# A change to a kernel

A Trainium2 kernel in raw Bass. Each change is traced through the code before it is run; then its result is given, and at the end why.

## The inputs

The reference program's inputs, by name, type and shape:

~~~text
dense_ctx: float32 [1024, 16]
ids: int32 [1024, 32]
tbl_0: float32 [125000, 64]
tbl_1: float32 [1000, 64]
tbl_2: float32 [125000, 64]
tbl_3: float32 [12500, 64]
tbl_4: float32 [125000, 64]
tbl_5: float32 [12500, 64]
tbl_6: float32 [1250, 64]
tbl_7: float32 [1000, 64]
tbl_8: float32 [12500, 64]
tbl_9: float32 [1000, 64]
tbl_10: float32 [12500, 64]
tbl_11: float32 [1000, 64]
tbl_12: float32 [12500, 64]
tbl_13: float32 [1250, 64]
tbl_14: float32 [1250, 64]
tbl_15: float32 [12500, 64]
tbl_16: float32 [12500, 64]
tbl_17: float32 [1000, 64]
tbl_18: float32 [12500, 64]
tbl_19: float32 [1250, 64]
tbl_20: float32 [1250, 64]
tbl_21: float32 [1000, 64]
tbl_22: float32 [1250, 64]
tbl_23: float32 [1250, 64]
tbl_24: float32 [1250, 64]
tbl_25: float32 [1250, 64]
tbl_26: float32 [1000, 64]
tbl_27: float32 [1000, 64]
tbl_28: float32 [1000, 64]
tbl_29: float32 [1000, 64]
tbl_30: float32 [1000, 64]
tbl_31: float32 [1000, 64]
W_top1: float32 [512, 512]
b_top1: float32 [512]
W_top2: float32 [512, 256]
b_top2: float32 [256]
W_top3: float32 [256, 1]
L0_rec_W: float32 [496, 64, 64]
~~~

## The kernel

This version passes the check below.

~~~python
import concourse.bass as bass
from concourse import mybir
from contextlib import ExitStack
FP32 = mybir.dt.float32
INT32 = mybir.dt.int32
ALU = mybir.AluOpType
ACT = mybir.ActivationFunctionType
BATCH, FIELDS, DIM, DENSE = 1024, 32, 64, 16
PAIRS = FIELDS * (FIELDS - 1) // 2
HID1, HID2 = 512, 256
PART = 128
HALF = 512
HALVES = BATCH // HALF
TILES = HALF // PART
LEVELS = FIELDS // 2
KT = 4
STEPS = [(m, mp) for m in reversed(range(LEVELS)) for mp in range(m, LEVELS)]
NS = len(STEPS)
COL = {step: PART * n for n, step in enumerate(STEPS)}
BLOCKS = []
for n, (m, mp) in enumerate(STEPS):
    BLOCKS += [(n, 0)] if mp == m else [(n, 0), (n, 1)]
GROUP = 4
GROUPS = len(BLOCKS) // GROUP
GROUPS_PER_KT = GROUPS // KT
LAG = 2
LRING, PRING, XRING = 3, 5, 4
LAST_BLOCK_OF_STEP = {s: b for b, (s, _) in enumerate(BLOCKS)}
def pair_row(i, j):
    return i * (2 * FIELDS - i - 1) // 2 + j - i - 1
def groups_after(s):
    done = s - LAG
    return [g for g in range(GROUPS) if BLOCKS[GROUP * g + GROUP - 1][0] == done]
def groups_left():
    return [g for g in range(GROUPS) if BLOCKS[GROUP * g + GROUP - 1][0] > NS - 1 - LAG]
def transposes_after(m, mp):
    return mp == max(m, LEVELS - 2)
def place(block):
    g = block // GROUP
    return g // GROUPS_PER_KT, 32 * (block % GROUP) + 2 * (g % GROUPS_PER_KT)
def top1_runs():
    runs = {}
    singles = []
    for b, (s, side) in enumerate(BLOCKS):
        m, mp = STEPS[s]
        kt, part = place(b)
        if m == mp:
            singles.append((kt, part + 1, pair_row(2 * m, 2 * m + 1), 0))
            continue
        runs.setdefault((2 * m + side, kt, b % GROUP), []).append((part, pair_row(2 * m + side, 2 * mp)))
    out = []
    for (_, kt, _), rows in runs.items():
        at = 0
        for n in range(1, len(rows) + 1):
            if n == len(rows) or rows[n][0] != rows[n - 1][0] + 2 or rows[n][1] != rows[n - 1][1] + 4:
                out.append((kt, *rows[at], n - at))
                at = n
    return out + singles
def build(nc, dense_ctx, ids, tables, W_top1, b_top1, W_top2, b_top2, W_top3, W, y):
    ctx = ExitStack()
    with ctx:
        def sb(name, shape, dt=FP32):
            return ctx.enter_context(nc.sbuf_tensor(name, shape, dt))
        def sem(name):
            return ctx.enter_context(nc.semaphore(name))
        ids_sb = sb("ids_sb", [PART, BATCH // PART, FIELDS], INT32)
        dense_sb = sb("dense_sb", [PART, BATCH // PART, DENSE])
        rows = sb("rows", [PART, XRING, TILES, 2 * DIM])
        xT = sb("xT", [PART, HALVES, LEVELS, HALF])
        Wsb = sb("Wsb", [PART, NS * PART])
        prod = sb("prod", [PART, PRING, 2, HALF])
        w1 = sb("w1", [PART, KT, HID1])
        w1d = sb("w1d", [DENSE, HID1])
        w2 = sb("w2", [PART, HID1 // PART, HID2])
        w3 = sb("w3", [PART, HID2 // PART])
        b1 = sb("b1", [PART, HID1 // PART])
        b2 = sb("b2", [PART, HID2 // PART])
        zT = sb("zT", [PART, KT, HALF])
        denseT = sb("denseT", [DENSE, HALVES, HALF])
        h1T = sb("h1T", [PART, HID1 // PART, HALF])
        h2T = sb("h2T", [PART, HID2 // PART, HALF])
        ysb = sb("ysb", [1, HALVES, HALF])
        ident = sb("ident", [PART, PART])
        pick = sb("pick", [PART, 62])
        left = ctx.enter_context(nc.psum_tensor("left", [PART, LRING, 2, HALF], FP32))
        zacc = ctx.enter_context(nc.psum_tensor("zacc", [PART, HALF], FP32))
        xps = ctx.enter_context(nc.psum_tensor("xps", [PART, HALF], FP32))
        ids_in = sem("ids_in")
        dense_in = sem("dense_in")
        consts_in = sem("consts_in")
        w1_in = sem("w1_in")
        w1_zeroed = sem("w1_zeroed")
        w_zeroed = sem("w_zeroed")
        w_in = [sem(f"w_in{m}") for m in range(LEVELS)]
        rows_in = [sem(f"rows_in{r}") for r in range(XRING)]
        ident_zeroed = sem("ident_zeroed")
        ident_made = sem("ident_made")
        pick_zeroed = sem("pick_zeroed")
        pick_made = sem("pick_made")
        x_transposed = sem("x_transposed")
        x_ready = sem("x_ready")
        dense_transposed = sem("dense_transposed")
        dense_ready = sem("dense_ready")
        left_ready = sem("left_ready")
        prod_ready = sem("prod_ready")
        groups_summed = sem("groups_summed")
        z_ready = sem("z_ready")
        h1_summed = sem("h1_summed")
        h1_ready = sem("h1_ready")
        h2_summed = sem("h2_summed")
        h2_ready = sem("h2_ready")
        y_summed = sem("y_summed")
        y_ready = sem("y_ready")
        y_out = sem("y_out")
        runs = top1_runs()
        block = ctx.enter_context(nc.Block())
        @block.sync
        def _(sp):
            sp.dma_start(ids_sb[:, :, :], ids.rearrange("(t p) f -> p t f", p=PART)).then_inc(ids_in, 16)
            sp.dma_start(dense_sb[:, :, :], dense_ctx.rearrange("(t p) k -> p t k", p=PART)).then_inc(dense_in, 16)
            for m in reversed(range(LEVELS)):
                col = COL[(m, m)]
                for side in range(2):
                    i = 2 * m + side
                    n = FIELDS - 1 - i
                    if n == 0:
                        continue
                    at = col + (DIM if side == 0 else PART)
                    sp.dma_start(
                        Wsb[DIM * side:DIM * side + DIM, at:at + n * DIM].rearrange("d (p e) -> d p e", e=DIM),
                        W[pair_row(i, i + 1):pair_row(i, i + 1) + n, :, :].rearrange("p d e -> d p e"),
                    ).then_inc(w_in[m], 16)
            sp.wait_ge(w1_zeroed, 1)
            for kt, part, row, n in runs:
                if n == 0:
                    dst, src = w1[part:part + 1, kt, :], W_top1[row:row + 1, :]
                    sp.dma_start(dst, src).then_inc(w1_in, 16)
                else:
                    for two in range(2):
                        src = W_top1[row + two:row + two + 4 * (n - 1) + 1:4, :]
                        dst = w1[part + two:part + two + 2 * (n - 1) + 1:2, kt, :]
                        sp.dma_start(dst, src).then_inc(w1_in, 16)
            sp.dma_start(w1d[:, :], W_top1[PAIRS:PAIRS + DENSE, :]).then_inc(consts_in, 16)
            sp.dma_start(w2[:, :, :], W_top2.rearrange("(k p) n -> p k n", p=PART)).then_inc(consts_in, 16)
            sp.dma_start(w3[:, :], W_top3.rearrange("(k p) n -> p (k n)", p=PART),
                         allow_slow_non_contiguous=True).then_inc(consts_in, 16)
            sp.dma_start(b1[:, :], b_top1.rearrange("(k p) -> p k", p=PART),
                         allow_slow_non_contiguous=True).then_inc(consts_in, 16)
            sp.dma_start(b2[:, :], b_top2.rearrange("(k p) -> p k", p=PART),
                         allow_slow_non_contiguous=True).then_inc(consts_in, 16)
            for h in range(HALVES):
                sp.wait_ge(y_ready, h + 1)
                sp.dma_start(y[HALF * h:HALF * h + HALF, :].rearrange("b n -> n b"), ysb[0:1, h, :]).then_inc(y_out, 16)
            sp.wait_ge(y_out, 16 * HALVES)
        @block.gpsimd
        def _(pool):
            nc.gpsimd.memset(ident[:, :], 0.0).then_inc(ident_zeroed, 1)
            pool.wait_ge(ident_zeroed, 1)
            nc.gpsimd.affine_select(out=ident[:, :], in_=ident[:, :], compare_op=ALU.not_equal, fill=1.0,
                                    base=0, pattern=[[-1, PART]], channel_multiplier=1).then_inc(ident_made, 1)
            pool.wait_ge(ids_in, 16)
            for h in range(HALVES):
                for m in reversed(range(LEVELS)):
                    n = LEVELS * h + LEVELS - 1 - m
                    if n >= XRING:
                        pool.wait_ge(x_transposed, n - XRING + 1)
                    for t in range(TILES):
                        for side in range(2):
                            f = 2 * m + side
                            nc.gpsimd.indirect_dma_start(
                                rows[:, n % XRING, t, DIM * side:DIM * side + DIM], None, tables[f][:, :],
                                bass.IndirectOffsetOnAxis(ap=ids_sb[:, TILES * h + t, f:f + 1], axis=0),
                            ).then_inc(rows_in[n % XRING], 16)
        @block.tensor
        def _(pe):
            def transpose_level(n):
                pe.wait_ge(rows_in[n % XRING], 16 * 2 * TILES * (n // XRING + 1))
                if n == 0:
                    pe.wait_ge(ident_made, 1)
                    pe.wait_ge(dense_ready, HALVES)
                else:
                    pe.wait_ge(x_ready, n)
                for t in range(TILES):
                    last = nc.tensor.transpose(xps[:, PART * t:PART * t + PART], rows[:, n % XRING, t, :], ident[:, :])
                last.then_inc(x_transposed, 1)
            def sum_group(h, g):
                part, k = g // GROUPS_PER_KT, g % GROUPS_PER_KT
                pe.wait_ge(prod_ready, NS * h + BLOCKS[GROUP * g + GROUP - 1][0] + 1)
                if k == 0 and KT * h + part > 0:
                    pe.wait_ge(z_ready, KT * h + part)
                for q in range(GROUP):
                    s, side = BLOCKS[GROUP * g + q]
                    last = nc.tensor.matmul(zacc[32 * q:32 * q + 32, :], pick[:, 30 - 2 * k:62 - 2 * k],
                                            prod[:, (NS * h + s) % PRING, side, :],
                                            start=(k == 0), stop=(k == GROUPS_PER_KT - 1), skip_group_check=True)
                last.then_inc(groups_summed, 1)
            pe.wait_ge(ident_made, 1)
            pe.wait_ge(dense_in, 16)
            for h in range(HALVES):
                if h:
                    pe.wait_ge(dense_ready, h)
                for t in range(TILES):
                    last = nc.tensor.transpose(xps[0:DENSE, PART * t:PART * t + PART],
                                               dense_sb[:, TILES * h + t, :], ident[:, :])
                last.then_inc(dense_transposed, 1)
            transpose_level(0)
            pe.wait_ge(w_zeroed, 1)
            pe.wait_ge(pick_made, 2)
            for h in range(HALVES):
                for s, (m, mp) in enumerate(STEPS):
                    at = NS * h + s
                    if mp == m:
                        pe.wait_ge(x_ready, LEVELS * h + LEVELS - m)
                        if h == 0:
                            pe.wait_ge(w_in[m], 16 if m == LEVELS - 1 else 32)
                    if at >= LRING:
                        pe.wait_ge(prod_ready, at - LRING + 1)
                    if h and s < LRING:
                        pe.wait_ge(h2_ready, 2 * h)
                        pe.wait_ge(y_ready, h)
                    col = COL[(m, mp)]
                    for side in range(1 if mp == m else 2):
                        half = slice(DIM * side, DIM * side + DIM)
                        last = nc.tensor.matmul(left[:, at % LRING, side, :], Wsb[half, col:col + PART],
                                                xT[half, h, m, :], start=True, stop=True)
                    last.then_inc(left_ready, 1)
                    if transposes_after(m, mp) and LEVELS * h + LEVELS - m < LEVELS * HALVES:
                        transpose_level(LEVELS * h + LEVELS - m)
                    for g in groups_after(s):
                        sum_group(h, g)
                for g in groups_left():
                    sum_group(h, g)
                pe.wait_ge(prod_ready, NS * (h + 1))
                pe.wait_ge(z_ready, KT * (h + 1))
                if h == 0:
                    pe.wait_ge(w1_in, 16 * sum(2 if n else 1 for *_, n in runs))
                    pe.wait_ge(consts_in, 16 * 5)
                for o in range(HID1 // PART):
                    cols = slice(PART * o, PART * o + PART)
                    for k in range(KT):
                        nc.tensor.matmul(left[:, o // 2, o % 2, :], w1[:, k, cols], zT[:, k, :],
                                         start=(k == 0), stop=False)
                    nc.tensor.matmul(left[:, o // 2, o % 2, :], w1d[:, cols], denseT[:, h, :],
                                     start=False, stop=True).then_inc(h1_summed, 1)
                for o in range(HID2 // PART):
                    for k in range(HID1 // PART):
                        if o == 0:
                            pe.wait_ge(h1_ready, HID1 // PART * h + k + 1)
                        last = nc.tensor.matmul(left[:, 2, o, :], w2[:, k, PART * o:PART * o + PART], h1T[:, k, :],
                                                start=(k == 0), stop=(k == HID1 // PART - 1))
                    last.then_inc(h2_summed, 1)
                for k in range(HID2 // PART):
                    pe.wait_ge(h2_ready, HID2 // PART * h + k + 1)
                    last = nc.tensor.matmul(left[0:1, 0, 0, :], w3[:, k:k + 1], h2T[:, k, :],
                                            start=(k == 0), stop=(k == HID2 // PART - 1))
                last.then_inc(y_summed, 1)
        @block.vector
        def _(dve):
            nc.vector.memset(pick[:, :], 0.0).then_inc(pick_zeroed, 1)
            for m in range(LEVELS):
                last = nc.vector.memset(Wsb[0:DIM, COL[(m, m)]:COL[(m, m)] + DIM], 0.0)
            last.then_inc(w_zeroed, 1)
            nc.vector.memset(w1[:, :, :], 0.0).then_inc(w1_zeroed, 1)
            dve.wait_ge(pick_zeroed, 1)
            nc.vector.memset(pick[0:DIM, 30:31], 1.0).then_inc(pick_made, 1)
            nc.vector.memset(pick[DIM:PART, 31:32], 1.0).then_inc(pick_made, 1)
            for h in range(HALVES):
                for s, (m, mp) in enumerate(STEPS):
                    at = NS * h + s
                    dve.wait_ge(left_ready, at + 1)
                    if at >= PRING:
                        old = at - PRING
                        g = LAST_BLOCK_OF_STEP[old % NS] // GROUP
                        dve.wait_ge(groups_summed, GROUPS * (old // NS) + g + 1)
                    sides = 1 if mp == m else 2
                    xj = xT[:, h, mp, :].unsqueeze(1).broadcast_to([PART, sides, HALF])
                    nc.vector.tensor_tensor(prod[:, at % PRING, 0:sides, :], left[:, at % LRING, 0:sides, :],
                                            xj, ALU.mult).then_inc(prod_ready, 1)
        @block.scalar
        def _(act):
            for h in range(HALVES):
                act.wait_ge(dense_transposed, h + 1)
                nc.scalar.copy(denseT[:, h, :], xps[0:DENSE, :]).then_inc(dense_ready, 1)
            def copy_level(n):
                act.wait_ge(x_transposed, n + 1)
                nc.scalar.copy(xT[:, n // LEVELS, LEVELS - 1 - n % LEVELS, :], xps[:, :]).then_inc(x_ready, 1)
            def copy_part(h, g):
                if g % GROUPS_PER_KT == GROUPS_PER_KT - 1:
                    part = g // GROUPS_PER_KT
                    act.wait_ge(groups_summed, GROUPS * h + g + 1)
                    if h:
                        act.wait_ge(h1_summed, HID1 // PART * h)
                    nc.scalar.copy(zT[:, part, :], zacc[:, :]).then_inc(z_ready, 1)
            copy_level(0)
            for h in range(HALVES):
                for s, (m, mp) in enumerate(STEPS):
                    if transposes_after(m, mp) and LEVELS * h + LEVELS - m < LEVELS * HALVES:
                        copy_level(LEVELS * h + LEVELS - m)
                    for g in groups_after(s):
                        copy_part(h, g)
                for g in groups_left():
                    copy_part(h, g)
                act.wait_ge(consts_in, 16 * 5)
                for o in range(HID1 // PART):
                    act.wait_ge(h1_summed, HID1 // PART * h + o + 1)
                    if h:
                        act.wait_ge(h2_summed, HID2 // PART * h)
                    nc.scalar.activation(h1T[:, o, :], left[:, o // 2, o % 2, :], ACT.Relu,
                                         bias=b1[:, o:o + 1]).then_inc(h1_ready, 1)
                for o in range(HID2 // PART):
                    act.wait_ge(h2_summed, HID2 // PART * h + o + 1)
                    if h:
                        act.wait_ge(y_summed, h)
                    nc.scalar.activation(h2T[:, o, :], left[:, 2, o, :], ACT.Relu,
                                         bias=b2[:, o:o + 1]).then_inc(h2_ready, 1)
                act.wait_ge(y_summed, h + 1)
                nc.scalar.copy(ysb[0:1, h, :], left[0:1, 0, 0, :]).then_inc(y_ready, 1)
TABLES = [f"tbl_{f}" for f in range(FIELDS)]
INPUTS = ["dense_ctx", "ids", *TABLES, "W_top1", "b_top1", "W_top2", "b_top2", "W_top3", "L0_rec_W"]
def kernel(**inputs):
    import numpy as np
    import concourse.bacc as bacc
    from concourse.bass_utils import run_bass_kernel_spmd
    nc = bacc.Bacc("TRN2", target_bir_lowering=False, num_devices=1)
    arrays, aps = {}, {}
    for name in INPUTS:
        a = np.ascontiguousarray(inputs[name])
        arrays[f"in_{name}"] = a
        aps[name] = nc.dram_tensor(f"in_{name}", a.shape, mybir.dt.from_np(a.dtype), kind="ExternalInput").ap()
    y = nc.dram_tensor("out_y", (BATCH, 1), FP32, kind="ExternalOutput").ap()
    build(nc, aps["dense_ctx"], aps["ids"], [aps[t] for t in TABLES], aps["W_top1"], aps["b_top1"],
          aps["W_top2"], aps["b_top2"], aps["W_top3"], aps["L0_rec_W"], y)
    r = run_bass_kernel_spmd(nc, [arrays], core_ids=[0])
    return r.results[0]["out_y"]
~~~

## The check

Each version is built for the chip and then run in the instruction-level simulator with its race detector on. The run must end, and the outputs must be finite and agree with the reference within bounds. A version can fail by a data race, a semaphore race, a deadlock, NaN or inf, wrong values, a read of memory that it has not written, or a refusal by the build. The simulator fills memory that was never written with NaN and refuses most reads of bytes that still belong to an earlier tile.

## Change 1, to the kernel above

~~~diff
--- before.py
+++ after.py
@@ -5,57 +5,64 @@
 INT32 = mybir.dt.int32
 ALU = mybir.AluOpType
 ACT = mybir.ActivationFunctionType
+FP32R = mybir.dt.float32r
 BATCH, FIELDS, DIM, DENSE = 1024, 32, 64, 16
 PAIRS = FIELDS * (FIELDS - 1) // 2
 HID1, HID2 = 512, 256
 PART = 128
 HALF = 512
 HALVES = BATCH // HALF
-TILES = HALF // PART
+TILES = BATCH // PART
 LEVELS = FIELDS // 2
 KT = 4
-STEPS = [(m, mp) for m in reversed(range(LEVELS)) for mp in range(m, LEVELS)]
-NS = len(STEPS)
-COL = {step: PART * n for n, step in enumerate(STEPS)}
-BLOCKS = []
-for n, (m, mp) in enumerate(STEPS):
-    BLOCKS += [(n, 0)] if mp == m else [(n, 0), (n, 1)]
+O1, O2 = HID1 // PART, HID2 // PART
+TURNS = [[(i, m) for m in range((i + 1) // 2, LEVELS)] for i in reversed(range(FIELDS))]
+FIRST = [sum(len(t) for t in TURNS[:n]) for n in range(FIELDS + 1)]
+BLOCKS = [b for t in TURNS for b in t]
+NB = len(BLOCKS)
 GROUP = 4
-GROUPS = len(BLOCKS) // GROUP
+GROUPS = NB // GROUP
 GROUPS_PER_KT = GROUPS // KT
+CHUNK = 4
 LAG = 2
-LRING, PRING, XRING = 3, 5, 4
-LAST_BLOCK_OF_STEP = {s: b for b, (s, _) in enumerate(BLOCKS)}
+AHEAD = 4
+LRING, PRING, ROWRING, XRING, RAWRING = 3, 5, 5, 3, 3
 def pair_row(i, j):
     return i * (2 * FIELDS - i - 1) // 2 + j - i - 1
-def groups_after(s):
-    done = s - LAG
-    return [g for g in range(GROUPS) if BLOCKS[GROUP * g + GROUP - 1][0] == done]
+def chunks(n):
+    return (len(TURNS[n]) + CHUNK - 1) // CHUNK
+CHUNKS_BEFORE = [sum(chunks(k) for k in range(n)) for n in range(FIELDS + 1)]
+def prepares_after(n, k):
+    return n + 1 < FIELDS and k == max(0, len(TURNS[n]) - AHEAD)
+def ring_uses():
+    u, of_field, of_block = 2, [0, 1], []
+    for n, turn in enumerate(TURNS):
+        for k in range(len(turn)):
+            of_block.append(u)
+            u += 1
+            if prepares_after(n, k) and n + 1 > 1:
+                of_field.append(u)
+                u += 1
+    return of_field, of_block, u
+FIELD_USE, BLOCK_USE, TOP_USE = ring_uses()
+USER = {**{u: ("field", n) for n, u in enumerate(FIELD_USE)}, **{u: ("block", b) for b, u in enumerate(BLOCK_USE)}}
+def group_after(b):
+    done = b - LAG
+    return done // GROUP if done >= 0 and done % GROUP == GROUP - 1 else None
 def groups_left():
-    return [g for g in range(GROUPS) if BLOCKS[GROUP * g + GROUP - 1][0] > NS - 1 - LAG]
-def transposes_after(m, mp):
-    return mp == max(m, LEVELS - 2)
-def place(block):
-    g = block // GROUP
-    return g // GROUPS_PER_KT, 32 * (block % GROUP) + 2 * (g % GROUPS_PER_KT)
-def top1_runs():
+    return [g for g in range(GROUPS) if GROUP * g + GROUP - 1 + LAG >= NB]
+def place(b):
+    g = b // GROUP
+    return g // GROUPS_PER_KT, 32 * (b % GROUP) + 2 * (g % GROUPS_PER_KT)
+def top1_runs(n):
     runs = {}
-    singles = []
-    for b, (s, side) in enumerate(BLOCKS):
-        m, mp = STEPS[s]
-        kt, part = place(b)
-        if m == mp:
-            singles.append((kt, part + 1, pair_row(2 * m, 2 * m + 1), 0))
-            continue
-        runs.setdefault((2 * m + side, kt, b % GROUP), []).append((part, pair_row(2 * m + side, 2 * mp)))
-    out = []
-    for (_, kt, _), rows in runs.items():
-        at = 0
-        for n in range(1, len(rows) + 1):
-            if n == len(rows) or rows[n][0] != rows[n - 1][0] + 2 or rows[n][1] != rows[n - 1][1] + 4:
-                out.append((kt, *rows[at], n - at))
-                at = n
-    return out + singles
+    for b in range(FIRST[n], FIRST[n + 1]):
+        i, m = BLOCKS[b]
+        part, at = place(b)
+        for two in range(2):
+            if 2 * m + two > i:
+                runs.setdefault((part, b % GROUP, two), []).append((at + two, pair_row(i, 2 * m + two)))
+    return [(part, *rows[0], len(rows)) for (part, _, _), rows in runs.items()]
 def build(nc, dense_ctx, ids, tables, W_top1, b_top1, W_top2, b_top2, W_top3, W, y):
     ctx = ExitStack()
     with ctx:
@@ -63,41 +70,46 @@
             return ctx.enter_context(nc.sbuf_tensor(name, shape, dt))
         def sem(name):
             return ctx.enter_context(nc.semaphore(name))
-        ids_sb = sb("ids_sb", [PART, BATCH // PART, FIELDS], INT32)
-        dense_sb = sb("dense_sb", [PART, BATCH // PART, DENSE])
-        rows = sb("rows", [PART, XRING, TILES, 2 * DIM])
-        xT = sb("xT", [PART, HALVES, LEVELS, HALF])
-        Wsb = sb("Wsb", [PART, NS * PART])
-        prod = sb("prod", [PART, PRING, 2, HALF])
+        ids_sb = sb("ids_sb", [PART, TILES, FIELDS], INT32)
+        dense_sb = sb("dense_sb", [PART, TILES, DENSE])
+        rows = sb("rows", [PART, ROWRING, TILES, 2, DIM])
+        xT = sb("xT", [PART, LEVELS, BATCH])
+        xsplit = sb("xsplit", [PART, XRING, 2, BATCH], FP32R)
+        wraw = sb("wraw", [PART, RAWRING, LEVELS * PART])
+        wsplit = sb("wsplit", [PART, 2, LEVELS * PART], FP32R)
+        prod = sb("prod", [PART, PRING, BATCH])
         w1 = sb("w1", [PART, KT, HID1])
         w1d = sb("w1d", [DENSE, HID1])
-        w2 = sb("w2", [PART, HID1 // PART, HID2])
-        w3 = sb("w3", [PART, HID2 // PART])
-        b1 = sb("b1", [PART, HID1 // PART])
-        b2 = sb("b2", [PART, HID2 // PART])
-        zT = sb("zT", [PART, KT, HALF])
-        denseT = sb("denseT", [DENSE, HALVES, HALF])
-        h1T = sb("h1T", [PART, HID1 // PART, HALF])
-        h2T = sb("h2T", [PART, HID2 // PART, HALF])
-        ysb = sb("ysb", [1, HALVES, HALF])
+        w2 = sb("w2", [PART, O1, HID2])
+        w3 = sb("w3", [PART, O2])
+        b1 = sb("b1", [PART, O1])
+        b2 = sb("b2", [PART, O2])
+        zT = sb("zT", [PART, KT, BATCH])
+        denseT = sb("denseT", [DENSE, BATCH])
         ident = sb("ident", [PART, PART])
         pick = sb("pick", [PART, 62])
-        left = ctx.enter_context(nc.psum_tensor("left", [PART, LRING, 2, HALF], FP32))
-        zacc = ctx.enter_context(nc.psum_tensor("zacc", [PART, HALF], FP32))
-        xps = ctx.enter_context(nc.psum_tensor("xps", [PART, HALF], FP32))
+        h1T, h2T = xT[:, 0:O1, :], xT[:, O1:O1 + O2, :]
+        ysb = xT[0:1, O1 + O2, :]
+        ring = ctx.enter_context(nc.psum_tensor("ring", [PART, LRING, HALVES, HALF], FP32))
+        zacc = ctx.enter_context(nc.psum_tensor("zacc", [PART, HALVES, HALF], FP32))
         ids_in = sem("ids_in")
         dense_in = sem("dense_in")
         consts_in = sem("consts_in")
         w1_in = sem("w1_in")
         w1_zeroed = sem("w1_zeroed")
-        w_zeroed = sem("w_zeroed")
-        w_in = [sem(f"w_in{m}") for m in range(LEVELS)]
-        rows_in = [sem(f"rows_in{r}") for r in range(XRING)]
+        pads_zeroed = sem("pads_zeroed")
+        w_in = [sem(f"w_in{r}") for r in range(RAWRING)]
+        w_high = sem("w_high")
+        w_low = sem("w_low")
+        rows_in = [sem(f"rows_in{r}") for r in range(ROWRING)]
         ident_zeroed = sem("ident_zeroed")
         ident_made = sem("ident_made")
         pick_zeroed = sem("pick_zeroed")
         pick_made = sem("pick_made")
+        rows_twice = sem("rows_twice")
         x_transposed = sem("x_transposed")
+        x_high = sem("x_high")
+        x_low = sem("x_low")
         x_ready = sem("x_ready")
         dense_transposed = sem("dense_transposed")
         dense_ready = sem("dense_ready")
@@ -112,34 +124,27 @@
         y_summed = sem("y_summed")
         y_ready = sem("y_ready")
         y_out = sem("y_out")
-        runs = top1_runs()
+        W1_DMAS = sum(len(top1_runs(n)) for n in range(FIELDS))
         block = ctx.enter_context(nc.Block())
         @block.sync
         def _(sp):
             sp.dma_start(ids_sb[:, :, :], ids.rearrange("(t p) f -> p t f", p=PART)).then_inc(ids_in, 16)
-            sp.dma_start(dense_sb[:, :, :], dense_ctx.rearrange("(t p) k -> p t k", p=PART)).then_inc(dense_in, 16)
-            for m in reversed(range(LEVELS)):
-                col = COL[(m, m)]
-                for side in range(2):
-                    i = 2 * m + side
-                    n = FIELDS - 1 - i
-                    if n == 0:
-                        continue
-                    at = col + (DIM if side == 0 else PART)
+            for n in range(1, FIELDS):
+                i = FIELDS - 1 - n
+                at = DIM * (1 - i % 2)
+                if n - RAWRING >= 1:
+                    sp.wait_ge(w_low, CHUNKS_BEFORE[n - RAWRING + 1])
+                for two in range(2):
                     sp.dma_start(
-                        Wsb[DIM * side:DIM * side + DIM, at:at + n * DIM].rearrange("d (p e) -> d p e", e=DIM),
+                        wraw[DIM * two:DIM * two + DIM, n % RAWRING, at:at + n * DIM].rearrange("d (p e) -> d p e", e=DIM),
                         W[pair_row(i, i + 1):pair_row(i, i + 1) + n, :, :].rearrange("p d e -> d p e"),
-                    ).then_inc(w_in[m], 16)
-            sp.wait_ge(w1_zeroed, 1)
-            for kt, part, row, n in runs:
-                if n == 0:
-                    dst, src = w1[part:part + 1, kt, :], W_top1[row:row + 1, :]
-                    sp.dma_start(dst, src).then_inc(w1_in, 16)
-                else:
-                    for two in range(2):
-                        src = W_top1[row + two:row + two + 4 * (n - 1) + 1:4, :]
-                        dst = w1[part + two:part + two + 2 * (n - 1) + 1:2, kt, :]
-                        sp.dma_start(dst, src).then_inc(w1_in, 16)
+                    ).then_inc(w_in[n % RAWRING], 16)
+                if n == 1:
+                    sp.dma_start(dense_sb[:, :, :], dense_ctx.rearrange("(t p) k -> p t k", p=PART)).then_inc(dense_in, 16)
+                    sp.wait_ge(w1_zeroed, 1)
+                for part, partition, row, count in top1_runs(n):
+                    sp.dma_start(w1[partition:partition + 2 * (count - 1) + 1:2, part, :],
+                                 W_top1[row:row + 2 * GROUP * (count - 1) + 1:2 * GROUP, :]).then_inc(w1_in, 16)
             sp.dma_start(w1d[:, :], W_top1[PAIRS:PAIRS + DENSE, :]).then_inc(consts_in, 16)
             sp.dma_start(w2[:, :, :], W_top2.rearrange("(k p) n -> p k n", p=PART)).then_inc(consts_in, 16)
             sp.dma_start(w3[:, :], W_top3.rearrange("(k p) n -> p (k n)", p=PART),
@@ -148,10 +153,9 @@
                          allow_slow_non_contiguous=True).then_inc(consts_in, 16)
             sp.dma_start(b2[:, :], b_top2.rearrange("(k p) -> p k", p=PART),
                          allow_slow_non_contiguous=True).then_inc(consts_in, 16)
-            for h in range(HALVES):
-                sp.wait_ge(y_ready, h + 1)
-                sp.dma_start(y[HALF * h:HALF * h + HALF, :].rearrange("b n -> n b"), ysb[0:1, h, :]).then_inc(y_out, 16)
-            sp.wait_ge(y_out, 16 * HALVES)
+            sp.wait_ge(y_ready, 1)
+            sp.dma_start(y.rearrange("b n -> n b"), ysb).then_inc(y_out, 16)
+            sp.wait_ge(y_out, 16)
         @block.gpsimd
         def _(pool):
             nc.gpsimd.memset(ident[:, :], 0.0).then_inc(ident_zeroed, 1)
@@ -159,162 +163,204 @@
             nc.gpsimd.affine_select(out=ident[:, :], in_=ident[:, :], compare_op=ALU.not_equal, fill=1.0,
                                     base=0, pattern=[[-1, PART]], channel_multiplier=1).then_inc(ident_made, 1)
             pool.wait_ge(ids_in, 16)
-            for h in range(HALVES):
-                for m in reversed(range(LEVELS)):
-                    n = LEVELS * h + LEVELS - 1 - m
-                    if n >= XRING:
-                        pool.wait_ge(x_transposed, n - XRING + 1)
-                    for t in range(TILES):
-                        for side in range(2):
-                            f = 2 * m + side
-                            nc.gpsimd.indirect_dma_start(
-                                rows[:, n % XRING, t, DIM * side:DIM * side + DIM], None, tables[f][:, :],
-                                bass.IndirectOffsetOnAxis(ap=ids_sb[:, TILES * h + t, f:f + 1], axis=0),
-                            ).then_inc(rows_in[n % XRING], 16)
+            for n in range(FIELDS):
+                f = FIELDS - 1 - n
+                if n >= ROWRING:
+                    pool.wait_ge(x_transposed, n - ROWRING + 1)
+                for t in range(TILES):
+                    nc.gpsimd.indirect_dma_start(
+                        rows[:, n % ROWRING, t, 0, :], None, tables[f][:, :],
+                        bass.IndirectOffsetOnAxis(ap=ids_sb[:, t, f:f + 1], axis=0),
+                    ).then_inc(rows_in[n % ROWRING], 16)
         @block.tensor
         def _(pe):
-            def transpose_level(n):
-                pe.wait_ge(rows_in[n % XRING], 16 * 2 * TILES * (n // XRING + 1))
-                if n == 0:
-                    pe.wait_ge(ident_made, 1)
-                    pe.wait_ge(dense_ready, HALVES)
+            def wait_ring(u):
+                if u < LRING:
+                    return
+                kind, k = USER[u - LRING]
+                if kind == "block":
+                    pe.wait_ge(prod_ready, k + 1)
                 else:
-                    pe.wait_ge(x_ready, n)
+                    pe.wait_ge(x_low, k + 1)
+                    pe.wait_ge(x_ready, k + 1)
+            def transpose_field(n):
+                u = FIELD_USE[n]
+                pe.wait_ge(rows_twice, n + 1)
+                wait_ring(u)
                 for t in range(TILES):
-                    last = nc.tensor.transpose(xps[:, PART * t:PART * t + PART], rows[:, n % XRING, t, :], ident[:, :])
+                    at = PART * (t % (TILES // HALVES))
+                    last = nc.tensor.transpose(ring[:, u % LRING, t // (TILES // HALVES), at:at + PART],
+                                               rows[:, n % ROWRING, t, :, :].rearrange("p a d -> p (a d)"), ident[:, :])
                 last.then_inc(x_transposed, 1)
-            def sum_group(h, g):
+            def sum_group(g):
                 part, k = g // GROUPS_PER_KT, g % GROUPS_PER_KT
-                pe.wait_ge(prod_ready, NS * h + BLOCKS[GROUP * g + GROUP - 1][0] + 1)
-                if k == 0 and KT * h + part > 0:
-                    pe.wait_ge(z_ready, KT * h + part)
-                for q in range(GROUP):
-                    s, side = BLOCKS[GROUP * g + q]
-                    last = nc.tensor.matmul(zacc[32 * q:32 * q + 32, :], pick[:, 30 - 2 * k:62 - 2 * k],
-                                            prod[:, (NS * h + s) % PRING, side, :],
-                                            start=(k == 0), stop=(k == GROUPS_PER_KT - 1), skip_group_check=True)
+                pe.wait_ge(prod_ready, GROUP * g + GROUP)
+                if k == 0 and part > 0:
+                    pe.wait_ge(z_ready, part)
+                for h in range(HALVES):
+                    for q in range(GROUP):
+                        last = nc.tensor.matmul(zacc[32 * q:32 * q + 32, h, :], pick[:, 30 - 2 * k:62 - 2 * k],
+                                                prod[:, (GROUP * g + q) % PRING, HALF * h:HALF * h + HALF],
+                                                start=(k == 0), stop=(k == GROUPS_PER_KT - 1), skip_group_check=True)
                 last.then_inc(groups_summed, 1)
             pe.wait_ge(ident_made, 1)
             pe.wait_ge(dense_in, 16)
-            for h in range(HALVES):
-                if h:
-                    pe.wait_ge(dense_ready, h)
-                for t in range(TILES):
-                    last = nc.tensor.transpose(xps[0:DENSE, PART * t:PART * t + PART],
-                                               dense_sb[:, TILES * h + t, :], ident[:, :])
-                last.then_inc(dense_transposed, 1)
-            transpose_level(0)
-            pe.wait_ge(w_zeroed, 1)
+            for t in range(TILES):
+                at = PART * (t % (TILES // HALVES))
+                last = nc.tensor.transpose(zacc[0:DENSE, t // (TILES // HALVES), at:at + PART], dense_sb[:, t, :], ident[:, :])
+            last.then_inc(dense_transposed, 1)
+            transpose_field(0)
+            transpose_field(1)
+            pe.wait_ge(dense_ready, 1)
+            pe.wait_ge(pads_zeroed, 1)
             pe.wait_ge(pick_made, 2)
-            for h in range(HALVES):
-                for s, (m, mp) in enumerate(STEPS):
-                    at = NS * h + s
-                    if mp == m:
-                        pe.wait_ge(x_ready, LEVELS * h + LEVELS - m)
-                        if h == 0:
-                            pe.wait_ge(w_in[m], 16 if m == LEVELS - 1 else 32)
-                    if at >= LRING:
-                        pe.wait_ge(prod_ready, at - LRING + 1)
-                    if h and s < LRING:
-                        pe.wait_ge(h2_ready, 2 * h)
-                        pe.wait_ge(y_ready, h)
-                    col = COL[(m, mp)]
-                    for side in range(1 if mp == m else 2):
-                        half = slice(DIM * side, DIM * side + DIM)
-                        last = nc.tensor.matmul(left[:, at % LRING, side, :], Wsb[half, col:col + PART],
-                                                xT[half, h, m, :], start=True, stop=True)
+            for n, turn in enumerate(TURNS):
+                if turn:
+                    pe.wait_ge(x_low, n + 1)
+                for k in range(len(turn)):
+                    b = FIRST[n] + k
+                    u = BLOCK_USE[b]
+                    if k % CHUNK == 0:
+                        pe.wait_ge(w_low, CHUNKS_BEFORE[n] + k // CHUNK + 1)
+                    wait_ring(u)
+                    for part in range(2):
+                        for h in range(HALVES):
+                            last = nc.tensor.matmul(ring[:, u % LRING, h, :], wsplit[:, n % 2, PART * k:PART * k + PART],
+                                                    xsplit[:, n % XRING, 1 - part, HALF * h:HALF * h + HALF],
+                                                    start=(part == 0), stop=(part == 1))
                     last.then_inc(left_ready, 1)
-                    if transposes_after(m, mp) and LEVELS * h + LEVELS - m < LEVELS * HALVES:
-                        transpose_level(LEVELS * h + LEVELS - m)
-                    for g in groups_after(s):
-                        sum_group(h, g)
-                for g in groups_left():
-                    sum_group(h, g)
-                pe.wait_ge(prod_ready, NS * (h + 1))
-                pe.wait_ge(z_ready, KT * (h + 1))
-                if h == 0:
-                    pe.wait_ge(w1_in, 16 * sum(2 if n else 1 for *_, n in runs))
-                    pe.wait_ge(consts_in, 16 * 5)
-                for o in range(HID1 // PART):
-                    cols = slice(PART * o, PART * o + PART)
+                    if prepares_after(n, k) and n + 1 > 1:
+                        transpose_field(n + 1)
+                    g = group_after(b)
+                    if g is not None:
+                        sum_group(g)
+            for g in groups_left():
+                sum_group(g)
+            pe.wait_ge(prod_ready, NB)
+            pe.wait_ge(w1_in, 16 * W1_DMAS)
+            pe.wait_ge(consts_in, 16 * 5)
+            for o in range(O1):
+                cols = slice(PART * o, PART * o + PART)
+                if o >= LRING:
+                    pe.wait_ge(h1_ready, o - LRING + 1)
+                for h in range(HALVES):
+                    at = slice(HALF * h, HALF * h + HALF)
+                    nc.tensor.matmul(ring[:, o % LRING, h, :], w1d[:, cols], denseT[:, at], start=True, stop=False)
                     for k in range(KT):
-                        nc.tensor.matmul(left[:, o // 2, o % 2, :], w1[:, k, cols], zT[:, k, :],
-                                         start=(k == 0), stop=False)
-                    nc.tensor.matmul(left[:, o // 2, o % 2, :], w1d[:, cols], denseT[:, h, :],
-                                     start=False, stop=True).then_inc(h1_summed, 1)
-                for o in range(HID2 // PART):
-                    for k in range(HID1 // PART):
-                        if o == 0:
-                            pe.wait_ge(h1_ready, HID1 // PART * h + k + 1)
-                        last = nc.tensor.matmul(left[:, 2, o, :], w2[:, k, PART * o:PART * o + PART], h1T[:, k, :],
-                                                start=(k == 0), stop=(k == HID1 // PART - 1))
-                    last.then_inc(h2_summed, 1)
-                for k in range(HID2 // PART):
-                    pe.wait_ge(h2_ready, HID2 // PART * h + k + 1)
-                    last = nc.tensor.matmul(left[0:1, 0, 0, :], w3[:, k:k + 1], h2T[:, k, :],
-                                            start=(k == 0), stop=(k == HID2 // PART - 1))
-                last.then_inc(y_summed, 1)
+                        if o == 0 and h == 0:
+                            pe.wait_ge(z_ready, k + 1)
+                        last = nc.tensor.matmul(ring[:, o % LRING, h, :], w1[:, k, cols], zT[:, k, at],
+                                                start=False, stop=(k == KT - 1))
+                last.then_inc(h1_summed, 1)
+            for o in range(O2):
+                for h in range(HALVES):
+                    for k in range(O1):
+                        if o == 0 and h == 0:
+                            pe.wait_ge(h1_ready, max(k, 1) + 1)
+                        last = nc.tensor.matmul(ring[:, (O1 + o) % LRING, h, :], w2[:, k, PART * o:PART * o + PART],
+                                                h1T[:, k, HALF * h:HALF * h + HALF], start=(k == 0), stop=(k == O1 - 1))
+                last.then_inc(h2_summed, 1)
+            for k in range(O2):
+                pe.wait_ge(h2_ready, k + 1)
+                for h in range(HALVES):
+                    last = nc.tensor.matmul(ring[0:1, (O1 + O2) % LRING, h, :], w3[:, k:k + 1],
+                                            h2T[:, k, HALF * h:HALF * h + HALF], start=(k == 0), stop=(k == O2 - 1))
+            last.then_inc(y_summed, 1)
         @block.vector
         def _(dve):
             nc.vector.memset(pick[:, :], 0.0).then_inc(pick_zeroed, 1)
-            for m in range(LEVELS):
-                last = nc.vector.memset(Wsb[0:DIM, COL[(m, m)]:COL[(m, m)] + DIM], 0.0)
-            last.then_inc(w_zeroed, 1)
+            nc.vector.memset(wsplit[:, 1, 0:DIM].bitcast(FP32), 0.0).then_inc(pads_zeroed, 1)
             nc.vector.memset(w1[:, :, :], 0.0).then_inc(w1_zeroed, 1)
             dve.wait_ge(pick_zeroed, 1)
             nc.vector.memset(pick[0:DIM, 30:31], 1.0).then_inc(pick_made, 1)
             nc.vector.memset(pick[DIM:PART, 31:32], 1.0).then_inc(pick_made, 1)
-            for h in range(HALVES):
-                for s, (m, mp) in enumerate(STEPS):
-                    at = NS * h + s
-                    dve.wait_ge(left_ready, at + 1)
-                    if at >= PRING:
-                        old = at - PRING
-                        g = LAST_BLOCK_OF_STEP[old % NS] // GROUP
-                        dve.wait_ge(groups_summed, GROUPS * (old // NS) + g + 1)
-                    sides = 1 if mp == m else 2
-                    xj = xT[:, h, mp, :].unsqueeze(1).broadcast_to([PART, sides, HALF])
-                    nc.vector.tensor_tensor(prod[:, at % PRING, 0:sides, :], left[:, at % LRING, 0:sides, :],
-                                            xj, ALU.mult).then_inc(prod_ready, 1)
+            def weights_low(n, c):
+                dve.wait_ge(w_high, n)
+                i = FIELDS - 1 - n
+                first = DIM * (1 - i % 2) if c == 0 else PART * CHUNK * c
+                cols = slice(first, PART * min(len(TURNS[n]), CHUNK * (c + 1)))
+                nc.vector.tensor_tensor(wsplit[DIM:PART, n % 2, cols], wraw[DIM:PART, n % RAWRING, cols],
+                                        wsplit[DIM:PART, n % 2, cols].bitcast(FP32), ALU.subtract).then_inc(w_low, 1)
+            def field_low(n):
+                dve.wait_ge(x_high, n + 1)
+                u = FIELD_USE[n]
+                nc.vector.tensor_tensor(xsplit[:, n % XRING, 1, :], ring[:, u % LRING, :, :].rearrange("p h c -> p (h c)"),
+                                        xsplit[:, n % XRING, 0, :].bitcast(FP32), ALU.subtract).then_inc(x_low, 1)
+            weights_low(1, 0)
+            field_low(0)
+            field_low(1)
+            for n, turn in enumerate(TURNS):
+                for k, (i, m) in enumerate(turn):
+                    b = FIRST[n] + k
+                    u = BLOCK_USE[b]
+                    dve.wait_ge(left_ready, b + 1)
+                    if k == 0:
+                        dve.wait_ge(x_ready, n + 1)
+                    if b >= PRING:
+                        dve.wait_ge(groups_summed, (b - PRING) // GROUP + 1)
+                    nc.vector.tensor_tensor(prod[:, b % PRING, :], ring[:, u % LRING, :, :].rearrange("p h c -> p (h c)"),
+                                            xT[:, m, :], ALU.mult).then_inc(prod_ready, 1)
+                    if n + 1 < FIELDS:
+                        for c in range(chunks(n + 1)):
+                            if k == min(CHUNK * c, len(turn) - 1):
+                                weights_low(n + 1, c)
+                    if n + 1 < FIELDS and n + 1 > 1 and k == min(max(0, len(turn) - AHEAD) + 1, len(turn) - 1):
+                        field_low(n + 1)
         @block.scalar
         def _(act):
-            for h in range(HALVES):
-                act.wait_ge(dense_transposed, h + 1)
-                nc.scalar.copy(denseT[:, h, :], xps[0:DENSE, :]).then_inc(dense_ready, 1)
-            def copy_level(n):
+            def copy_rows(n):
+                act.wait_ge(rows_in[n % ROWRING], 16 * TILES * (n // ROWRING + 1))
+                nc.scalar.copy(rows[:, n % ROWRING, :, 1, :], rows[:, n % ROWRING, :, 0, :]).then_inc(rows_twice, 1)
+            def copy_field(n):
+                u = FIELD_USE[n]
                 act.wait_ge(x_transposed, n + 1)
-                nc.scalar.copy(xT[:, n // LEVELS, LEVELS - 1 - n % LEVELS, :], xps[:, :]).then_inc(x_ready, 1)
-            def copy_part(h, g):
-                if g % GROUPS_PER_KT == GROUPS_PER_KT - 1:
-                    part = g // GROUPS_PER_KT
-                    act.wait_ge(groups_summed, GROUPS * h + g + 1)
-                    if h:
-                        act.wait_ge(h1_summed, HID1 // PART * h)
-                    nc.scalar.copy(zT[:, part, :], zacc[:, :]).then_inc(z_ready, 1)
-            copy_level(0)
-            for h in range(HALVES):
-                for s, (m, mp) in enumerate(STEPS):
-                    if transposes_after(m, mp) and LEVELS * h + LEVELS - m < LEVELS * HALVES:
-                        copy_level(LEVELS * h + LEVELS - m)
-                    for g in groups_after(s):
-                        copy_part(h, g)
-                for g in groups_left():
-                    copy_part(h, g)
-                act.wait_ge(consts_in, 16 * 5)
-                for o in range(HID1 // PART):
-                    act.wait_ge(h1_summed, HID1 // PART * h + o + 1)
-                    if h:
-                        act.wait_ge(h2_summed, HID2 // PART * h)
-                    nc.scalar.activation(h1T[:, o, :], left[:, o // 2, o % 2, :], ACT.Relu,
-                                         bias=b1[:, o:o + 1]).then_inc(h1_ready, 1)
-                for o in range(HID2 // PART):
-                    act.wait_ge(h2_summed, HID2 // PART * h + o + 1)
-                    if h:
-                        act.wait_ge(y_summed, h)
-                    nc.scalar.activation(h2T[:, o, :], left[:, 2, o, :], ACT.Relu,
-                                         bias=b2[:, o:o + 1]).then_inc(h2_ready, 1)
-                act.wait_ge(y_summed, h + 1)
-                nc.scalar.copy(ysb[0:1, h, :], left[0:1, 0, 0, :]).then_inc(y_ready, 1)
+                if n >= XRING:
+                    act.wait_ge(left_ready, FIRST[n - XRING + 1])
+                flat = ring[:, u % LRING, :, :].rearrange("p h c -> p (h c)")
+                nc.scalar.copy(xsplit[:, n % XRING, 0, :], flat).then_inc(x_high, 1)
+                f = FIELDS - 1 - n
+                half = slice(DIM * (f % 2), DIM * (f % 2) + DIM)
+                nc.scalar.copy(xT[half, f // 2, :], flat[half, :]).then_inc(x_ready, 1)
+            def weights_high(n):
+                i = FIELDS - 1 - n
+                act.wait_ge(w_in[n % RAWRING], 32 * ((n - 1) // RAWRING + 1 if n % RAWRING else n // RAWRING))
+                if n > 2:
+                    act.wait_ge(left_ready, FIRST[n - 1])
+                cols = slice(DIM * (1 - i % 2), PART * len(TURNS[n]))
+                nc.scalar.copy(wsplit[:, n % 2, cols], wraw[:, n % RAWRING, cols]).then_inc(w_high, 1)
+            def copy_part(g):
+                part = g // GROUPS_PER_KT
+                act.wait_ge(groups_summed, g + 1)
+                nc.scalar.copy(zT[:, part, :], zacc[:, :, :].rearrange("p h c -> p (h c)")).then_inc(z_ready, 1)
+            weights_high(1)
+            act.wait_ge(dense_transposed, 1)
+            nc.scalar.copy(denseT[:, :], zacc[0:DENSE, :, :].rearrange("p h c -> p (h c)")).then_inc(dense_ready, 1)
+            copy_rows(0)
+            copy_field(0)
+            copy_rows(1)
+            copy_field(1)
+            for n, turn in enumerate(TURNS):
+                if turn and n + 1 < FIELDS:
+                    weights_high(n + 1)
+                    copy_rows(n + 1)
+                for k in range(len(turn)):
+                    if prepares_after(n, k) and n + 1 > 1:
+                        copy_field(n + 1)
+                    g = group_after(FIRST[n] + k)
+                    if g is not None and g % GROUPS_PER_KT == GROUPS_PER_KT - 1:
+                        copy_part(g)
+            copy_part(GROUPS - 1)
+            act.wait_ge(consts_in, 16 * 5)
+            for o in range(O1):
+                act.wait_ge(h1_summed, o + 1)
+                nc.scalar.activation(h1T[:, o, :], ring[:, o % LRING, :, :].rearrange("p h c -> p (h c)"), ACT.Relu,
+                                     bias=b1[:, o:o + 1]).then_inc(h1_ready, 1)
+            for o in range(O2):
+                act.wait_ge(h2_summed, o + 1)
+                nc.scalar.activation(h2T[:, o, :], ring[:, (O1 + o) % LRING, :, :].rearrange("p h c -> p (h c)"), ACT.Relu,
+                                     bias=b2[:, o:o + 1]).then_inc(h2_ready, 1)
+            act.wait_ge(y_summed, 1)
+            nc.scalar.copy(ysb, ring[0:1, (O1 + O2) % LRING, :, :].rearrange("p h c -> p (h c)")).then_inc(y_ready, 1)
 TABLES = [f"tbl_{f}" for f in range(FIELDS)]
 INPUTS = ["dense_ctx", "ids", *TABLES, "W_top1", "b_top1", "W_top2", "b_top2", "W_top3", "L0_rec_W"]
 def kernel(**inputs):
~~~

### Trace

1. The diff in order.
   - Constants: `TILES` becomes 8; `TURNS`, `FIRST` and `BLOCKS` replace `STEPS`. Rings are L 3, prod 5, rows 5, x 3, raw 3.
   - Helpers: `ring_uses`, `USER`, `place`, `top1_runs(n)`.
   - Buffers: `rows` gains a doubled axis; `xsplit` and `wsplit` are float32r; `wraw` is new; `h1T`, `h2T` and `ysb` alias `xT`. PSUM holds `ring` (6 banks) and `zacc` (2).
   - Semaphores: `pads_zeroed`, `w_high`, `w_low`, `rows_twice`, `x_high` and `x_low` are added.
   - Queues: sync loads `wraw` per field; gpsimd gathers one field at a time; tensor, vector and scalar are rewritten.

2. Space. Bytes per partition: ids 1024, dense 512, rows 20480, xT 65536, xsplit 24576, wraw 24576, wsplit 16384, prod 20480, w1 8192, w1d 2048, w2 4096, w3+b1+b2 32, zT 16384, denseT 4096, ident 512, pick 248. The total is 209176. The Trainium skill's SBUF page gives about 208 KiB usable, so about 3,700 bytes remain. PSUM is exactly 8 banks.

3. Block numbering. Turn n has i = 31−n. Lengths are 0,1,1,2,2,...,15,15,16, which sum to 256, so GROUPS is 64 and GROUPS_PER_KT is 16. `place` reaches 96+30+1 = 127. `FIRST[1]` is 0 and `FIRST[2]` is 1.

4. Weight columns. For n=1, i=30, `at` is 64 and one block ends at 128. For n=2, i=29, `at` is 0 and 128 columns make one block. For n=31, 64+31·64 = 2048 = 16·128. Who writes columns 0:64 when i is even? Those n are odd, so slot 1, which `memset(wsplit[:, 1, 0:DIM].bitcast(FP32), 0.0)` fills; PE waits `pads_zeroed`. Later copies into slot 1 start at 64, so the zeros stay.

5. Arithmetic. Both halves of `wraw` hold W. `weights_high` rounds all 128 partitions; `weights_low` replaces 64:128 by W minus the rounded value. `rows` is doubled, so the transpose puts x in both halves, split into high and low. Two passes add (Wh+Wl)·xl and (Wh+Wl)·xh. The in-place subtract uses identical access patterns starting at partition 64 on every operand, and closes.

6. `w_in`. n=1 waits 32 on slot 1; n=3 on slot 0 waits 32·1; n=4 waits 32·2; n=31 on slot 1 waits 32·11, its eleventh use. Can n=4's DMA add before n=1's wait passes? Sync waits `w_low >= CHUNKS_BEFORE[2]` = 1, after `weights_low(1,0)`, after `w_high`, after that wait. No.

7. `wsplit` reuse. `weights_high(n)` waits `left_ready >= FIRST[n-1]`, which covers turn n−2, the slot's last reader. n=2 is the first use of slot 0. PE waits for chunk `CHUNKS_BEFORE[n] + k//CHUNK + 1`. DVE issues every chunk: with len 4 and two chunks next, c=1 goes at k=min(4,3)=3.

8. Gathers. `rows_in` waits 128·(n//5+1). Reuse at n=5 waits `x_transposed >= 1`; PE's transpose waits `rows_twice`, so ACT's read of the slot is covered, as is its later write.

9. `xsplit` reuse. Field n waits `FIRST[n-2]`, all blocks of turns up to n−3, the slot's last reader. `field_low` inherits the order through `x_high`.

10. Ring. Field uses 0, 1; block 0 is use 2; field 2 use 3; block 1 use 4; field 3 use 5; block 2 use 6. Use 3 waits field 0 through `x_low >= 1` and `x_ready >= 1`, covering both readers. Use 4 waits field 1. At turn 31 no field follows, and block uses wait `prod_ready`.

11. Suspicion: `field_low(n)` starts at `x_high`, while ACT's second copy into `xT` still reads the same ring slot. Nothing orders the two, and they share banks and quadrants. Both are reads; the bytes are unchanged, so no value depends on the order. The Trainium skill's PSUM page counts reads by two engines on one bank and quadrant as a collision on the chip. Whether the simulator's detector counts read against read is not shown. This stays open as the main risk.

12. Deadlock. After field use u, PE's next blocks take u+1 and u+2, which wait on blocks already multiplied; u+3 waits for the field. `field_low` runs after the product of the following block, which needs only u+1. Short turns: with length 1 it follows k=0; with length 2, k=1, before the next turn's `x_low` wait. The product of b=5 waits `groups_summed >= 1`; PE sums group 0 after block 5's matmul, needing products 0–3. `copy_rows(n+1)` is issued at the start of turn n, before PE needs it. No cycle.

13. Product operands. A block of turn n needs fields ≥ i; DVE waits `x_ready >= n+1`, including field i, which multiplies the zero pad, so no NaN arises there.

14. `zacc`. Dense transposes are copied out before PE passes `dense_ready`. Part p at k=0 waits `z_ready >= p`. Each `start` clears its own bank and quadrant. `groups_left` yields only 63; ACT copies 15, 31 and 47 in the loop, then 63.

15. `top1_runs`. A run's blocks step by 4, hence rows by 8 and partitions by 2, matching both strides. The pad row is dropped by `2 * m + two > i`; memset leaves it zero, ordered by `w1_zeroed`.

16. Tail. `h1T` overwrites `xT` only after `h1_summed`, after `prod_ready >= 256`. Ring slot 0 for o=3 waits `h1_ready >= 1`; h2's slot 1 waits 2; slot 2 follows the wait for 4; y uses slot 0 after that. `ysb` sits in its own level 6, past `h2T`.

17. Operand legality. DVE takes one PSUM input at most; each matmul writes 512 fp32 columns in one bank; GpSimd touches SBUF only. The float32r operands are written by copies and subtracts in that dtype, with zeros as the exception.

18. Weighing. No missing wait for a write was found. The riskiest new access is `field_low` and ACT's `xT` copy reading one ring slot together; reuse of that slot is closed by PE's paired `x_low` and `x_ready` waits, and the overlap itself is read against read. The forecast is a pass, with a bank-conflict report as the leading alternative.

Verdict before the run: it passes the check (chance of passing: 73 in 100).

### Result

The version failed with a data race.

~~~text
PsumBankConflict: PSUM bank conflict (core 0): DVE READ(ring) and the earlier Activation READ(ring) both use PSUM bank 0, partitions 64-95, and nothing orders them: the earlier instruction is Activation instruction #5 and engine DVE is only synchronized with Activation instructions through #4.
Prior Instruction I-4624 : ACT TensorCopy out=[dt.float32@xT_set+1063936:[[16384, 64], [1, 1024]]] in=[dt.float32@ring_set+196608:[[3072, 64], [1, 1024]]]  update:S[x_ready]++1
Current Instruction I-3607 : DVE TensorTensor wait:S[x_high]>=1 out=[dt.float32r@xsplit_set+1024:[[6144, 128], [1, 1024]]] in=[dt.float32@ring_set:[[3072, 128], [1, 1024]], dt.float32@xsplit_set:[[6144, 128], [1, 1024]]] op=AluOpType.subtract  update:S[x_low]++1
~~~

## Trying a fix

Step 11 left this open: I-4624 is ACT's `xT` copy in `copy_field(0)`, and I-3607, `field_low(0)`, waits only `x_high>=1`, reaching Activation #4, not #5. DVE must also await `x_ready`; that orders the two `ring` readers for every field.

~~~diff
--- before.py
+++ after.py
@@ -284,4 +284,5 @@
             def field_low(n):
                 dve.wait_ge(x_high, n + 1)
+                dve.wait_ge(x_ready, n + 1)
                 u = FIELD_USE[n]
                 nc.vector.tensor_tensor(xsplit[:, n % XRING, 1, :], ring[:, u % LRING, :, :].rearrange("p h c -> p (h c)"),
~~~

Each `copy_field(n)` adds one to `x_ready` straight after `x_high`, with no ACT wait between, so `n + 1` names exactly its second read and the new wait closes no cycle. PE already orders slot reuse behind both readers. No space or increment changes. The remaining risk is a fault hidden behind this early stop, such as float32r accuracy or a later ordering gap; the recounted ring, weight and tail waits show none, so a pass is likely. Chance of passing: 88 in 100.

The patched version passed the check.

The run confirms that the added wait removes the reported conflict and that no other fault stops this check; the patched version was not run on a chip. The patch cures the fault: DVE's subtract now starts after ACT's second read. It gives up the overlap of those two reads and keeps the rest of the change. A wait on `x_low` before ACT's `xT` copy would also order the pair, but no run tested it.

## Why change 1 failed

The rule is on the Trainium skill's PSUM page: two engines in one bank and quadrant at once collide, reads against reads included. Before the change `xps` had a single reader, ACT, and PE waited for `x_ready` before refilling it. A chip would be harmed if the reads overlap: that page measures ScalarE-read with VectorE-read raising `PSUM_COLLISION` and mostly returning wrong data. This kernel on a chip: not run.

The trace in hindsight. Step 11 found the exact pair and the missing order, then argued: "Both are reads; the bytes are unchanged, so no value depends on the order." The page it cited in the next sentence says that colliding reads mostly get wrong data, so that claim is false for reads that overlap on the chip. It also left the checker's view open; the result counts the PSUM bank conflict as a data race.

Step 18's "No missing wait for a write was found" is not false, but the step then set the overlap aside as "read against read" and forecast a pass. Step 10's paired waits protect the slot from reuse by PE; they do not order the two readers against each other.

Step 14's "`groups_left` yields only 63" is right, and step 2's total recounts to 209176. Step 12's "PE's next blocks take u+1 and u+2" is false in the first turns: after field 2 at use 3, use 4 is block 1 but use 5 is field 3. Its finding of no cycle stands, since the patched version, with one wait more, ran to its end.

To carry over. When two engines access the same PSUM bank and quadrant, even if both only read and even at different addresses, check that they are ordered against each other; ordering each reader against the writer is not enough.
